# A change to a kernel

A Trainium2 kernel in raw Bass. Each change is traced through the code before it is run; then its result is given, and at the end why.

## The inputs

From the reference program:

~~~python
kernel_name = 'mk_gnn_preln_d4_gnn_r16_1c521f'
~~~

The reference program's inputs, by name, type and shape:

~~~text
x: float32 [3125, 256]
src: int32 [103125]
dst: int32 [103125]
edge_attr_18: float32 [103125, 18]
edge_attr_64: float32 [103125, 64]
edge_type_8: int32 [103125]
edge_weight: float32 [103125]
L0_gnn_Wqkv: float32 [256, 512]
L0_gnn_bqkv: float32 [512]
L0_gnn_Wk_rpe: float32 [18, 128]
L0_gnn_bk_rpe: float32 [128]
L0_gnn_Wq_rpe: float32 [18, 128]
L0_gnn_bq_rpe: float32 [128]
L1_gnn_Wq: float32 [256, 256]
L1_gnn_bq: float32 [256]
L1_gnn_Wk: float32 [256, 256]
L1_gnn_bk: float32 [256]
L1_gnn_Wv: float32 [256, 256]
L1_gnn_bv: float32 [256]
L1_gnn_We: float32 [64, 32]
L1_gnn_be: float32 [32]
L1_gnn_Wo: float32 [256, 256]
L1_gnn_bo: float32 [256]
L1_gnn_ln1_g: float32 [256]
L1_gnn_ln1_b: float32 [256]
L1_gnn_ln2_g: float32 [256]
L1_gnn_ln2_b: float32 [256]
L1_gnn_W1: float32 [256, 1024]
L1_gnn_b1: float32 [1024]
L1_gnn_W2: float32 [1024, 256]
L1_gnn_b2: float32 [256]
L1_gnn_alpha: float32 [1]
L1_gnn_beta: float32 [1]
L2_gnn_weight: float32 [8, 256, 256]
L2_gnn_gamma: float32 [256]
L2_gnn_beta: float32 [256]
L3_gnn_W: float32 [256, 256]
L3_gnn_attn_l: float32 [4, 64]
L3_gnn_attn_r: float32 [4, 64]
L3_gnn_bias: float32 [256]
~~~

## The kernel

This version passes the check below. Parts that the changes do not touch are left out, as marked.

~~~python
from contextlib import ExitStack, contextmanager
import concourse.bass as bass
from concourse import mybir
F32 = mybir.dt.float32
BF16 = mybir.dt.bfloat16
I32 = mybir.dt.int32
ALU = mybir.AluOpType
ACT = mybir.ActivationFunctionType
AX_X = mybir.AxisListType.X
P = 128
N, DIM, E = 3125, 256, 103125
BN = P - 2
NB = -(-N // BN)
NR = NB * BN
LAST = N - (NB - 1) * BN
# ... lines 16 to 20 left out
T = 856
STEPS = T // G
PAIRS = G // 2
# ... lines 24 to 34 left out
GROUP = 5
# ... lines 36 to 58 left out
            def sem(name):
                s = nc.alloc_semaphore(f"{label}_{name}")
                sems.append(s)
                return s
# ... lines 63 to 72 left out
def build_constants(nc, C):
    with phase(nc, "const") as ph:
        pool_step = ph.sem("pool_step")
        with ph.block() as block:
            @block.gpsimd
            def _(pool):
# ... lines 79 to 103 left out
                for i in range(2):
                    link(pool.memset(C.columns[:, 1, BN + i:BN + i + 1], float(BN + 1 - i)))
# ... lines 106 to 116 left out
def sort_all(nc, C, A, x, by_src, by_dst, projected, kv0, q0):
# ... lines 118 to 140 left out
    def fill_blank(eng, order):
        eng.dma_start(order.rec[0:EP].rearrange("(s p c) w -> p s (c w)", p=P, c=G),
                      order.blank[:].rearrange("p c w -> p (c w)").unsqueeze(1).to_broadcast([P, STEPS, G * order.width])
# ... lines 144 to 148 left out
    with phase(nc, "sort") as ph:
# ... lines 150 to 176 left out
        duo_hi = ph.sbuf("duo_hi", [1, STEPS])
        duo_lo = ph.sbuf("duo_lo", [1, STEPS])
# ... lines 179 to 219 left out
        with ph.block() as block:
# ... lines 221 to 251 left out
            def _(dve):
# ... lines 253 to 255 left out
                for i, K in enumerate(keys_of):
# ... lines 257 to 259 left out
                    link(dve, dve.scalar_tensor_tensor(out=lo_i[:], in0=hi_i[:], scalar=-float(BN), in1=K.key[:], op0=ALU.mult, op1=ALU.add))
# ... lines 261 to 278 left out
        def position_ones(dve, K, hi_out, lo_out, cols, ready):
            for out, digit, size in ((hi_out, K.hi_b, NB), (lo_out, K.lo_b, P)):
                dve.tensor_tensor(out, iota_twice[:, 0:size, :].unsqueeze(1).to_broadcast([P, HALF, size, 2]),
                                  digit[:, cols].rearrange("p (m i) -> p m i", i=2).unsqueeze(2).to_broadcast([P, HALF, size, 2]),
                                  ALU.is_equal).then_inc(ready, 1)
        def lay_out(dve, O, counts, done):
# ... lines 285 to 300 left out
            duo = duo_at[:].rearrange("o (s m) -> o m s", m=PAIRS)
# ... lines 302 to 310 left out
        with ph.block() as block:
# ... lines 312 to 341 left out
            def _(sp):
                full = (NB - 1) * BN
                sp.wait_ge(x_cleared, 2)
                sp.dma_start(x[0:BN, 0:NB - 1, :], A["x"][0:full].rearrange("(b p) w -> p b w", p=BN)).then_inc(x_in, 16)
# ... lines 346 to 367 left out
        def scatter(K, attr_dram, words, beside):
# ... lines 369 to 388 left out
            with ph.block() as block:
# ... lines 390 to 407 left out
                def _(pool):
                    pool.wait_ge(O.blanked, 16)
                    def body(j, b, ahead, tail):
                        pool.wait_ge(words_ready, at(j, b)(1, 1))
                        pool.wait_ge(attrs_in[b // 2], j * 16 + (32 if tail else 16))
                        for d in range(PAIRS):
                            pool.wait_ge(pos_ready, at(j, b)(PAIRS, d + 1))
# ... lines 415 to 422 left out
                def _(act):
# ... lines 424 to 444 left out
                    def body(j, b, ahead, tail):
                        n = at(j, b)
                        for d in range(PAIRS):
                            act.wait_ge(table_moved, n(PAIRS, d + 1))
                            act.wait_ge(looked_up, n(G, 2 * d))
                            act.copy(table[0:NB, (d + 1) % 2, :], ps[0:NB, TABLE, 0:P]).then_inc(table_ready, 1)
                            if ahead and d == 0:
                                if not opening(j, b, 1):
                                    act.wait_ge(pos_ready, n(PAIRS, 0))
# ... lines 454 to 462 left out
                def _(dve):
# ... lines 464 to 474 left out
                    def body(j, b, ahead, tail):
                        n, u = at(j, b), b % 2
                        for h in range(2):
                            dve.wait_ge(keys_ready, n(2, h + 1))
                            for c in range(4 * h, 4 * h + 4):
                                first, mates = (0, P) if c % 2 else (1, 0)
                                end = P * (c % 4) + P
                                last = dve.scalar_tensor_tensor(out=junk[:, c, 0:P + mates].rearrange("p (t e) -> p t e", e=P),
                                                                in0=ps[:, 4 + h, end - P - mates:end].rearrange("p (t e) -> p t e", e=P),
                                                                scalar=key_cur[:, u, c:c + 1], in1=earlier[:, first:2, :],
# ... lines 485 to 499 left out
                def _(pe):
# ... lines 501 to 512 left out
                    def keys(j, b, h, first=False):
                        pe.wait_ge(seg_ready, at(j, b)(1, 1))
                        if not first:
# ... lines 516 to 524 left out
                    def body(j, b, ahead, tail):
                        n, u = at(j, b), b % 2
                        pe.wait_ge(turned_copied, n(2, 2))
                        for d in range(PAIRS):
                            pe.wait_ge(table_ready, n(PAIRS, d + 1))
# ... lines 530 to 545 left out
                    pe.wait_ge(table_ready, PAIRS * ISTEPS + 1)
# ... lines 547 to 668 left out
        class SecondPass:
            @staticmethod
            def store(sp, j):
                sp.wait_ge(qkv_staged, j * 2 + 2)
                sp.sem_inc(stores_begun, 1)
                sp.dma_start(kv0[bass.ds(j * BN, BN), :], kv_row[0:BN, :]).then_inc(kv_stored, 16)
# ... lines 675 to 759 left out
            @block.sync
            def _(sp):
                with nc.allow_non_contiguous_dma(reason="one word per tile"):
                    for i, K in enumerate(keys_of):
                        O = K.order
                        seg_word = O.rec[0:EP].rearrange("(t q) w -> q t w", q=P)[:, :, O.words["seg"]]
                        whole = (TB - 1) * P
                        sp.dma_start(K.seg_head[:, 0:TB - 1], seg_word[0, 0:whole].rearrange("(k p) -> p k", p=P)).then_inc(head_in[i], 16)
                        sp.dma_start(K.seg_head[0:TLAST, TB - 1:TB], seg_word[0, whole:T].rearrange("(t o) -> t o", o=1)).then_inc(head_in[i], 16)
                        sp.dma_start(K.seg_prev[1:P, 0:1], seg_word[P - 1, 0:P - 1].rearrange("(t o) -> t o", o=1)).then_inc(head_in[i], 16)
                        sp.dma_start(K.seg_prev[:, 1:TB - 1], seg_word[P - 1, P - 1:whole - 1].rearrange("(k p) -> p k", p=P)).then_inc(head_in[i], 16)
                        sp.dma_start(K.seg_prev[0:TLAST, TB - 1:TB], seg_word[P - 1, whole - 1:T - 1].rearrange("(t o) -> t o", o=1)).then_inc(head_in[i], 16)
            @block.vector
            def _(dve):
                for i, K in enumerate(keys_of):
                    dve.wait_ge(head_in[i], 16 * 5)
                    dve.tensor_tensor(K.seg_prev[:], K.seg_prev[:], K.seg_head[:], ALU.is_equal).then_inc(cont_step, 1)
                    dve.wait_ge(cont_step, 2 * i + 1)
                    dve.tensor_tensor(K.order.cont_key[:], K.seg_prev[:], K.seg_head[:], ALU.mult).then_inc(cont_step, 1)
                for i, K in enumerate(keys_of):
                    dve.wait_ge(cont_rows, i + 1)
                    dve.tensor_copy(K.order.cont_all[:, 0:512], ps[:, 2 * i, :])
                    dve.tensor_copy(K.order.cont_all[:, 512:TB * P], ps[:, 2 * i + 1, 0:TB * P - 512])
            @block.tensor
            def _(pe):
                for i, K in enumerate(keys_of):
                    pe.wait_ge(cont_step, 2 * i + 2)
                    for k in range(TB):
                        last = pe.matmul(ps[:, 2 * i + k // 4, P * (k % 4):P * (k % 4) + P],
                                         K.order.cont_key[:, k:k + 1].to_broadcast([P, P]), C.ident[:], start=True, stop=True)
                    last.then_inc(cont_rows, 1)
class Consts:
    pass
def make_constants(nc, ctx):
    def sb(name, shape, dt=F32):
        return ctx.enter_context(nc.sbuf_tensor(name, shape, dt))
    C = Consts()
    C.psum = ctx.enter_context(nc.psum_tensor("banks", [P, 8, 512], F32))
    C.ident, C.ident_b = sb("ident", [P, P]), sb("ident_b", [P, P], BF16)
    C.lower, C.upper = sb("lower", [P, P]), sb("upper", [P, P])
    C.ones, C.to_next = sb("ones", [P, P]), sb("to_next", [P, P])
    C.zeros_b = sb("zeros_b", [P, P], BF16)
    C.iota, C.iota_i, C.iota_b = sb("iota", [P, P]), sb("iota_i", [P, P], I32), sb("iota_b", [P, P], BF16)
    C.columns, C.minus_p = sb("columns", [P, 2, P]), sb("minus_p", [P, 1])
    C.far_blank = sb("far_blank", [P, DIM + 2 * MOST_HEADS])
    C.far_blanked = nc.alloc_semaphore("far_blanked")
    return C
def make_order(nc, ctx, label, attrs, width, **words):
    def sb(name, shape, dt=F32):
        return ctx.enter_context(nc.sbuf_tensor(f"{label}_{name}", shape, dt))
    O = Order(label, attrs, width, **words)
    O.rec = nc.dram_tensor(f"{label}_records", (EP, width), F32, kind="Internal").ap()
    O.has_edges = sb("has_edges", [P, NB])
    O.duo_block = sb("duo_block", [1, STEPS], I32)
    O.cont_key, O.cont_all = sb("cont_key", [P, TB]), sb("cont_all", [P, TB * P])
    O.blank = sb("blank", [P, G, width])
    O.blanked = nc.alloc_semaphore(f"{label}_blanked")
    return O
def blocks_of(eng, O, j, b, bufs):
    word = eng.value_load(O.duo_block[0:1, bass.ds(j * bufs + b, 1)])
    return [((word >> (5 * m)) & 31).with_bounds(min_val=0, max_val=NB - 1) for m in range(PAIRS)]
def edge_layer(nc, C, L, label, tab, q, acc, weights):
    kind, H, O, koff = L.kind, L.heads, L.order, L.koff
    MW, OW, ps = L.msg_width, L.out_width, C.psum
    word0 = 0 if kind < 3 else O.attrs
    RW = O.width - word0
    seg, lo, idx = (O.words[w] - word0 for w in ("seg", "lo", "idx"))
    HG = G * H
    dh = DIM // H
    QW = L.q_width
    DU = {0: 2, 1: PAIRS, 3: 1}[kind]
    HOT = F32 if kind < 3 else BF16
    BANKS = (1, 2, 5)
    HALF_BANKS = (1, 3)
    LO_BANKS = {0: (5, 5), 1: (3, 3), 3: (3, 2)}[kind]
    SEG_BANK = {1: 0, 3: 5}.get(kind)
    SCORE_AT = (0, 2 * P) if kind == 0 else (4, P)
    EXP_AT = 3 * P if kind == 0 else 2 * P
# ... lines 838 to 844 stand in the diff
        return lambda k, o: j * (UNROLL * k) + (b * k + o)
    def size(j):
        return FINAL if isinstance(j, int) and j == ROUNDS - 1 else UNROLL
    def first_steps(j, b, n):
        return isinstance(j, int) and j * UNROLL + b < n
    def before(j, b, lag):
        if b >= lag:
            return j, b - lag
        return None if isinstance(j, int) and j == 0 else (j - 1, UNROLL + b - lag)
    def after(j, b, lead):
        if b + lead < size(j):
            return j, b + lead
        return None if isinstance(j, int) and j == ROUNDS - 1 else (j + 1, b + lead - UNROLL)
    def turn_of(j, b):
        return j * (UNROLL // BUFS) + b // BUFS
    def steps(eng, body):
        for j in repeated(eng, ROUNDS - 1):
            for b in range(UNROLL):
                body(j, b)
        for b in range(FINAL):
            body(ROUNDS - 1, b)
    def drained(body):
        for b in range(FINAL, FINAL + 3):
            body(ROUNDS - 1, b)
    def lagging(j, b, lag):
        if b < size(j):
            return before(j, b, lag)
        return (j, b - lag) if b - lag < FINAL else None
    with phase(nc, label) as ph:
        rec = ph.sbuf("rec", [P, UNROLL, G, RW])
        reci = rec[:].bitcast(I32)
        kv = ph.sbuf("kv", [P, BUFS, G, koff + OW])
        hot = ph.sbuf("hot", [P, 2, G, P])
        hot_t = ph.sbuf("hot_t", [P, 2, G, P], HOT)
        apart = ph.sbuf("apart", [P, G, P], BF16)
        off = ph.sbuf("off", [P, G, P], BF16)
        lo_b = ph.sbuf("lo_b", [P, G], BF16)
        tied = ph.sbuf("tied", [P, G])
        column = ph.sbuf("column", [P, 2, G])
        seg_wide = ph.sbuf("seg_wide", [P, G, H])
        pen = ph.sbuf("pen", [HG, 3, P + 1])
        run_max = ph.sbuf("run_max", [HG, P])
        seg_max = ph.sbuf("seg_max", [HG, P])
        last_max = ph.sbuf("last_max", [HG, P])
        below = ph.sbuf("below", [HG, P])
        expo = ph.sbuf("expo", [HG, P])
        score = ph.sbuf("score", [P, G, H])
        score_raw = ph.sbuf("score_raw", [P, G, H])
        pair_sums = ph.sbuf("pair_sums", [P, HELD, PAIRS, OW])
        if kind == 0:
            K = G // 2 * O.width
            w_attr = ph.sbuf("w_attr", [K, 2, 2 * QW])
            attr_t = ph.sbuf("attr_t", [K, 2, 2, P])
        if kind == 3:
            q_left = ph.sbuf("q_left", [P, NB, H])
            q_parts = ph.sbuf("q_parts", [P, NB, 3, H], BF16)
            right = ph.sbuf("right", [P, G, H])
        cleared = ph.sem("cleared")
        weights_in = ph.sem("weights_in")
        rec_in = [ph.sem(f"rec_in{i}") for i in range(UNROLL // LOAD)]
        gathered = [[ph.sem(f"gathered{b}{h}") for h in range(2)] for b in range(BUFS)]
        gathers_begun = ph.sem("gathers_begun")
        cols_ready = ph.sem("cols_ready")
        lo_rows = ph.sem("lo_rows")
        lo_apart = ph.sem("lo_apart")
        hot_t_ready = ph.sem("hot_t_ready")
        front_turned = ph.sem("front_turned")
        front_copied = ph.sem("front_copied")
        seg_turned = ph.sem("seg_turned")
        attrs_copied = ph.sem("attrs_copied")
        at_edges = ph.sem("at_edges")
        edges_used = ph.sem("edges_used")
        score_done = ph.sem("score_done")
        score_turned = ph.sem("score_turned")
        below_done = ph.sem("below_done")
        max_kept = ph.sem("max_kept")
        exp_done = ph.sem("exp_done")
        exp_turned = ph.sem("exp_turned")
        tail_copied = ph.sem("tail_copied")
        turns_begun = ph.sem("turns_begun")
        placed = ph.sem("placed")
        off_ready = ph.sem("off_ready")
        hot_ready = ph.sem("hot_ready")
        msg_done = ph.sem("msg_done")
        summed = ph.sem("summed")
        sums_copied = ph.sem("sums_copied")
        ends_out = ph.sem("ends_out")
        added = ph.sem("added")
        acc_kept = ph.sem("acc_kept")
        dve_set = ph.sem("dve_set")
        keyed = ph.sem("keyed")
        scanned = ph.sem("scanned")
        parts_ready = ph.sem("parts_ready")
        keyed_links = {0: 2, 1: 3, 3: 1}[kind]
        with ph.block() as block:
            @block.sync
            def _(sp):
                if kind == 0:
                    sp.wait_ge(cleared, 1)
                    for c in range(G // 2):
                        for i, (w, bias) in enumerate(weights):
                            r0 = c * O.width
                            cols = slice(i * QW, i * QW + QW)
                            sp.dma_start(w_attr[r0:r0 + O.attrs, c % 2, cols], w).then_inc(weights_in, 16)
                            r0 += O.words["one"]
                            sp.dma_start(w_attr[r0:r0 + 1, c % 2, cols], bias.rearrange("(o n) -> o n", o=1)).then_inc(weights_in, 16)
                records = O.rec.rearrange("(t p) w -> p t w", p=P)
                def body(j, b):
                    if b % LOAD:
                        return
                    some = min(LOAD, size(j) - b)
                    if not first_steps(j, b, UNROLL):
                        sp.wait_ge(score_done, at(j, b)(1, some) - UNROLL)
                    sp.dma_start(rec[:, b:b + some].rearrange("p s c w -> p (s c) w"),
                                 records[:, bass.ds(j * (UNROLL * G) + b * G, some * G), word0:O.width]).then_inc(rec_in[b // LOAD], 16)
                steps(sp, body)
            @block.gpsimd
            def _(pool):
                if kind == 0:
                    pool.memset(w_attr[:], 0.0).then_inc(cleared, 1)
                def body(j, b):
                    r = b % BUFS
                    pool.wait_ge(rec_in[b // LOAD], j * 16 + 16)
                    for c in range(G):
                        if c % 4 == 0:
                            if not first_steps(j, b, BUFS):
                                pool.wait_ge(summed, at(j, b)(PAIRS, c // 2 + 2) - BUFS * PAIRS)
                            pool.sem_inc(gathers_begun, 1)
                        pool.indirect_dma_start(kv[:, r, c, 0:koff + DIM], None, tab,
                                                bass.IndirectOffsetOnAxis(ap=reci[:, b, c, idx:idx + 1], axis=0)
                                                ).then_inc(gathered[r][c // 4], 16)
                steps(pool, body)
            @block.tensor
            def _(pe):
                if kind == 0:
                    pe.wait_ge(weights_in, 16 * 16)
                if kind == 3:
                    pe.wait_ge(parts_ready, 5)
                def spread_lo(j, b, h):
                    n = at(j, b)
                    if h == 0:
                        pe.wait_ge(cols_ready, n(1, 1))
                    if kind < 3:
                        pe.wait_ge(lo_apart, n(2, h))
                    elif not first_steps(j, b, 1):
                        pe.wait_ge(lo_apart, n(2, h) - 1)
                    for c in range(4):
                        last = pe.matmul(ps[:, LO_BANKS[h], P * c:P * c + P], lo_b[:, 4 * h + c:4 * h + c + 1].to_broadcast([P, P]),
                                         C.ident_b[:], start=True, stop=True)
                    last.then_inc(lo_rows, 1)
                def front(j, b):
                    n = at(j, b)
                    spread_lo(j, b, 0)
                    if kind == 3:
                        spread_lo(j, b, 1)
                    if kind == 0:
                        pe.wait_ge(attrs_copied, n(1, 0))
                        if not first_steps(j, b, 3):
                            pe.wait_ge(below_done, n(1, 1) - 3)
                            pe.wait_ge(tail_copied, n(1, 1) - 3)
                        for u in range(2):
                            last = pe.transpose(ps[0:K, 0, P * u:P * u + P],
                                                rec[:, b, 4 * u:4 * u + 4, :].rearrange("p c w -> p (c w)"), C.ident[:])
                        last.then_inc(front_turned, 1)
                        return
                    pe.wait_ge(front_copied, n(1, 0))
                    if kind == 1 and not first_steps(j, b, 3):
                        pe.wait_ge(tail_copied, n(1, 1) - 3)
                    pe.matmul(ps[0:HG, SEG_BANK, 0:P], seg_wide[:].rearrange("p g h -> p (g h)"), C.to_next[:],
                              start=True, stop=True).then_inc(front_turned, 1)
                def turn_seg(j, b):
                    n = at(j, b)
                    pe.wait_ge(front_copied, n(1, 0))
                    if not first_steps(j, b, 4):
                        pe.wait_ge(sums_copied, n(PAIRS, 1) - 3 * PAIRS)
                    pe.matmul(ps[0:HG, 6, OW:OW + P], seg_wide[:].rearrange("p g h -> p (g h)"), C.to_next[:],
                              start=True, stop=True).then_inc(seg_turned, 1)
                def expand_half(j, b, h):
                    n = at(j, b)
                    blocks = blocks_of(pe, O, j, b, UNROLL)
                    first = HALF_BANKS[h]
                    if not first_steps(j, b, 1):
                        pe.wait_ge(edges_used, n(2, h) - 1)
                    pe.wait_ge(attrs_copied, n(1, 1))
                    for i in range(2):
                        mine = slice(K // 2 * i, K // 2 * i + K // 2)
                        pe.matmul(ps[:, first + i, :], attr_t[mine, b % 2, h, :], w_attr[mine].rearrange("k c w -> k (c w)"),
                                  start=True, stop=False, skip_group_check=True)
                    pe.wait_ge(hot_t_ready, n(2, h + 1))
                    for i in range(2):
                        rows = q[:, bass.ds(blocks[2 * h + i], 1), :].rearrange("p o w -> p (o w)")
                        for c in range(2):
                            last = pe.matmul(ps[:, first + i, 2 * QW * c + QW:2 * QW * c + 2 * QW], hot_t[:, b % 2, 4 * h + 2 * i + c, :], rows,
                                             start=False, stop=(c == 1), skip_group_check=True)
                    last.then_inc(at_edges, 1)
                def expand(j, b, pairs):
                    n = at(j, b)
                    blocks = blocks_of(pe, O, j, b, UNROLL)
# ... lines 1043 to 1050 left out
                    for m in pairs:
                        bank = BANKS[(PAIRS * b + m) % 3]
                        out = ps[:, bank, :].rearrange("p (c w) -> p c w", c=2)
                        rows = q[:, bass.ds(blocks[m], 1), :].rearrange("p o w -> p (o w)")
                        if not (isinstance(j, int) and j == 0 and PAIRS * b + m < 3):
                            pe.wait_ge(edges_used, n(PAIRS, m) - 2)
# ... lines 1057 to 1061 left out
                def turn_scores(j, b):
# ... lines 1063 to 1067 left out
                    if not first_steps(j, b, 1):
# ... lines 1069 to 1074 left out
                def turn_back(j, b):
# ... lines 1076 to 1081 left out
                    if not first_steps(j, b, 1):
                        pe.wait_ge(tail_copied, n(1, 0))
                    if kind == 0 and not first_steps(j, b, 1):
                        pe.wait_ge(sums_copied, n(PAIRS, 2) - PAIRS)
# ... lines 1086 to 1089 left out
                def sums(j, b, h):
# ... lines 1091 to 1095 left out
                    for m in (2 * h, 2 * h + 1):
# ... lines 1097 to 1100 left out
                        if not (first_steps(j, b, 1) and m < 2):
                            pe.wait_ge(sums_copied, n(PAIRS, m) - 1)
# ... lines 1103 to 1107 left out
                def with_past(j, b, m):
                    n = at(j, b)
                    block = blocks_of(pe, O, j, b, UNROLL)[m]
                    if not (first_steps(j, b, 1) and m == 0):
                        pe.wait_ge(acc_kept, n(PAIRS, m))
                    pe.matmul(ps[:, 6 + m % 2, 0:OW], C.ident[0:BN, :],
                              acc[0:BN, bass.ds(block, 1), :].rearrange("p o w -> p (o w)"), start=False, stop=True).then_inc(summed, 1)
# ... lines 1115 to 1124 left out
                def body(j, b):
                    inside = b < size(j)
# ... lines 1127 to 1156 left out
                def body_by_halves(j, b):
                    inside = b < size(j)
# ... lines 1159 to 1177 left out
                def body_by_heads(j, b):
                    inside = b < size(j)
# ... lines 1180 to 1182 left out
                        turn_scores(*older)
                    if oldest:
                        sums(*oldest, 0)
                    if ahead:
                        expand(*ahead, None)
                    if beyond:
                        front(*beyond)
                    if older:
                        if oldest:
                            pe.wait_ge(msg_done, at(*oldest)(2, 2))
                        turn_back(*older)
                    if oldest:
                        sums(*oldest, 1)
                if kind == 0:
                    body = body_by_halves
                if kind == 3:
                    body = body_by_heads
                steps(pe, body)
                drained(body)
            @block.scalar
            def _(act):
                ends_rows = C.ends[0:T, 0:OW].rearrange("(i q) w -> q i w", q=2)
                def columns(j, b):
                    act.wait_ge(rec_in[b // LOAD], j * 16 + 16)
                    act.copy(lo_b[:], rec[:, b, :, lo])
                    act.copy(seg_wide[:], rec[:, b, :, seg:seg + 1].to_broadcast([P, G, H])).then_inc(cols_ready, 1)
                def part(j, b, h):
                    act.wait_ge(lo_rows, at(j, b)(2, h + 1))
                    act.activation(apart[:, 4 * h:4 * h + 4, :], ps[:, LO_BANKS[h], :].rearrange("p (c e) -> p c e", c=4), ACT.Abs,
                                   bias=C.minus_p[:]).then_inc(lo_apart, 1)
                def hot_rows(j, b, h):
                    n = at(j, b)
                    if not first_steps(j, b, 2):
                        act.wait_ge(at_edges, n(DU, 0) - DU)
                    act.wait_ge(lo_apart, n(2, h + 1))
                    act.activation(hot_t[:, b % 2, 4 * h:4 * h + 4, :], apart[:, 4 * h:4 * h + 4, :], ACT.Relu, bias=1.0, scale=-1.0
                                   ).then_inc(hot_t_ready, 1)
                def front(j, b):
                    n = at(j, b)
                    act.wait_ge(front_turned, n(1, 1))
                    if kind == 0:
                        if not first_steps(j, b, 2):
                            act.wait_ge(at_edges, n(DU, 0) - DU)
                        act.copy(attr_t[:, b % 2], ps[0:K, 0, 0:2 * P].rearrange("k (h e) -> k h e", h=2)).then_inc(attrs_copied, 1)
                        return
                    if not first_steps(j, b, 3):
                        act.wait_ge(max_kept, n(1, 0) - 2)
                    act.mul(pen[:, b % 3, 1:P], ps[0:HG, SEG_BANK, 1:P], BIG).then_inc(front_copied, 1)
                def penalties(j, b):
                    n = at(j, b)
                    act.wait_ge(seg_turned, n(1, 1))
                    if not first_steps(j, b, 3):
                        act.wait_ge(max_kept, n(1, 0) - 2)
                    act.mul(pen[:, b % 3, 1:P], ps[0:HG, 6, OW + 1:OW + P], BIG).then_inc(front_copied, 1)
                def one_hot(j, b, between=None):
                    n = at(j, b)
                    act.wait_ge(placed, n(2, 2))
                    for c in range(G):
                        last = act.activation(off[:, c, :], C.columns[:, c % 2, :], ACT.Abs, bias=column[:, b % 2, c:c + 1], scale=-1.0)
                    last.then_inc(off_ready, 1)
                    if between:
                        move_sums(*between, (2,))
                    if not first_steps(j, b, 2):
                        act.wait_ge(summed, n(PAIRS, 0) - PAIRS)
                    act.wait_ge(off_ready, n(1, 1))
                    act.activation(hot[:, b % 2], off[:], ACT.Relu, bias=1.0, scale=-1.0).then_inc(hot_ready, 1)
                def exponentials(j, b):
                    act.wait_ge(below_done, at(j, b)(1, 1))
                    act.activation(expo[:], below[:], ACT.Exp).then_inc(exp_done, 1)
                def tails(j, b):
                    act.wait_ge(exp_turned, at(j, b)(1, 1))
                    if kind == 0:
                        r = b % BUFS
                        act.copy(kv[:, r, :, koff + DIM:koff + MW], ps[:, 0, EXP_AT:EXP_AT + HG].rearrange("p (c h) -> p c h", c=G))
                        act.copy(kv[:, r, :, koff + MW:koff + OW], ps[:, 7, OW:OW + HG].rearrange("p (c h) -> p c h", c=G)
                                 ).then_inc(tail_copied, 1)
                        return
                    act.copy(kv[:, b % BUFS, :, koff + DIM:koff + OW].rearrange("p c (i h) -> p i c h", i=2),
# ... lines 1261 to 1268 stand in the diff
                        if kind == 1:
                            act.copy(acc[:, bass.ds(blocks[m], 1), :].rearrange("p o w -> p (o w)"), ps[:, 6 + m % 2, 0:OW]
                                     ).then_inc(acc_kept, 1)
                            act.copy(pair_sums[ENDS:P, b % HELD, m, :], ps[ENDS:P, 6 + m % 2, 0:OW]).then_inc(sums_copied, 1)
                            continue
# ... lines 1274 to 1284 stand in the diff
                    part(0, 0, h)
                front(0, 0)
                if kind == 0:
                    penalties(0, 0)
                for h in range(2):
                    hot_rows(0, 0, h)
                columns(0, 1)
                def body(j, b):
                    inside = b < size(j)
                    older, oldest = lagging(j, b, 1), lagging(j, b, 2)
                    ahead, beyond = (after(j, b, 1), after(j, b, 2)) if inside else (None, None)
                    if ahead:
                        part(*ahead, 0)
                        if kind == 3:
                            part(*ahead, 1)
                        front(*ahead)
                        hot_rows(*ahead, 0)
                        if kind == 3:
                            hot_rows(*ahead, 1)
                    if older:
                        exponentials(*older)
                    if oldest:
                        move_sums(*oldest, (0, 1))
                    if ahead and kind < 3:
                        part(*ahead, 1)
                        if kind == 0:
                            penalties(*ahead)
                        hot_rows(*ahead, 1)
                    if beyond:
                        columns(*beyond)
                    if older and kind < 3:
                        tails(*older)
                    if older:
                        one_hot(*older, oldest if kind == 1 else None)
                    elif oldest and kind == 1:
                        move_sums(*oldest, (2,))
                    if older and kind == 3:
                        tails(*older)
                    if oldest:
# ... lines 1324 to 1330 stand in the diff
                dve.memset(pen[:], -BIG).then_inc(dve_set, 1)
                dve.wait_ge(dve_set, 2)
                if kind == 3:
                    made = [0]
                    def split(ins):
                        made[0] += 1
                        ins.then_inc(parts_ready, 1)
                        dve.wait_ge(parts_ready, made[0])
                    split(dve.tensor_copy(q_parts[:, :, 0, :], q[:]))
                    split(dve.tensor_tensor(q_left[:], q[:], q_parts[:, :, 0, :], ALU.subtract))
                    split(dve.tensor_copy(q_parts[:, :, 1, :], q_left[:]))
                    split(dve.tensor_tensor(q_left[:], q_left[:], q_parts[:, :, 1, :], ALU.subtract))
                    split(dve.tensor_copy(q_parts[:, :, 2, :], q_left[:]))
                def tie(j, b):
                    n = at(j, b)
                    dve.tensor_tensor(tied[:], rec[:, b, :, seg], O.cont_all[:, bass.ds(n(G, 0), G)], ALU.is_equal).then_inc(placed, 1)
                def place(j, b):
                    n = at(j, b)
                    if not first_steps(j, b, 2):
                        dve.wait_ge(off_ready, n(1, 0) - 1)
                    dve.wait_ge(placed, n(2, 1))
                    dve.scalar_tensor_tensor(out=column[:, b % 2, :], in0=tied[:], scalar=float(BN), in1=rec[:, b, :, lo],
                                             op0=ALU.mult, op1=ALU.max).then_inc(placed, 1)
                def scan(j, b, beside):
                    n = at(j, b)
                    behind = pen[:, b % 3]
                    dve.wait_ge(score_turned, n(1, 1))
                    dve.wait_ge(front_copied, n(1, 1))
                    bank, c0 = SCORE_AT
                    sc_t = ps[0:HG, bank, c0:c0 + P]
                    dve.tensor_tensor_scan(run_max[:], behind[:, 0:P], sc_t, -BIG, ALU.add, ALU.max).then_inc(scanned, 1)
                    if beside:
                        tie(*beside)
                    dve.wait_ge(scanned, n(2, 1))
                    dve.tensor_tensor_scan(seg_max[:, ::-1], behind[:, 1:P + 1][:, ::-1], run_max[:, ::-1], -BIG,
                                           ALU.add, ALU.max).then_inc(scanned, 1)
                    if beside:
                        place(*beside)
                    dve.wait_ge(scanned, n(2, 2))
                    dve.wait_ge(exp_turned, n(1, 0))
                    dve.tensor_tensor(below[:], sc_t, seg_max[:], ALU.subtract).then_inc(below_done, 1)
                    dve.scalar_tensor_tensor(out=last_max[:], in0=behind[:, 1:P + 1], scalar=0.0, in1=seg_max[:],
                                             op0=ALU.is_lt, op1=ALU.mult).then_inc(max_kept, 1)
                def add_sums(j, b, blocks, m):
                    n = at(j, b)
                    dve.wait_ge(sums_copied, n(PAIRS, m + 1))
                    if not (first_steps(j, b, 1) and m == 0):
                        dve.wait_ge(added, n(PAIRS, m))
                    rows = acc[:, bass.ds(blocks[m], 1), :].rearrange("p o w -> p (o w)")
                    dve.tensor_tensor(rows, pair_sums[:, b % HELD, m, :], rows, ALU.add).then_inc(added, 1)
                def weigh(j, b, h):
                    if h == 0:
                        dve.wait_ge(tail_copied, at(j, b)(1, 1))
                    t, r = slice(4 * h, 4 * h + 4), b % BUFS
                    v4 = kv[:, r, t, koff:koff + DIM].rearrange("p c (h d) -> p c h d", h=H)
                    exps = kv[:, r, t, koff + DIM:koff + MW]
                    if kind == 3:
                        exps = ps[:, 0, 2 * P:2 * P + HG].rearrange("p (c h) -> p c h", h=H)[:, t]
                    dve.tensor_tensor(v4, v4, bc(exps, dh), ALU.mult).then_inc(msg_done, 1)
                def bank_of(b, m):
                    return ps[:, BANKS[(PAIRS * b + m) % 3], :].rearrange("p (c w) -> p c w", c=2)
                def half_of(h):
                    first = HALF_BANKS[h]
                    return ps[:, first:first + 2, :].rearrange("p k (c w) -> p (k c) w", c=2)
                def key_half(j, b, h):
                    n, r = at(j, b), b % BUFS
                    if kind == 3 and h == 0:
                        dve.wait_ge(at_edges, n(1, 1))
                        dve.tensor_reduce(right[:], ps[:, 1, 0:3 * HG].rearrange("p (g i h) -> p g h i", g=G, i=3), AX_X, ALU.add
                                          ).then_inc(edges_used, 1)
                    dve.wait_ge(gathered[r][h], turn_of(j, b) * 64 + 64)
                    if kind == 0:
                        k4 = kv[:, r, 4 * h:4 * h + 4, 0:QW]
                        dve.wait_ge(at_edges, n(2, h + 1))
                        dve.tensor_tensor(k4, half_of(h)[:, :, 0:QW], k4, ALU.add).then_inc(keyed, 1)
                    if kind == 1:
                        t = slice(4 * h, 4 * h + 4)
                        k4 = kv[:, r, t, 0:QW].rearrange("p c (h d) -> p c h d", h=H)
                        ep = rec[:, b, t, 0:dh].unsqueeze(2).to_broadcast([P, 4, H, dh])
                        dve.tensor_tensor(k4, k4, ep, ALU.add).then_inc(keyed, 1)
                def multiply_half(j, b, h):
# ... lines 1412 to 1417 left out
                    for m in (2 * h, 2 * h + 1):
                        k2 = kv[:, r, 2 * m:2 * m + 2, 0:QW]
                        dve.wait_ge(at_edges, n(PAIRS, m + 1))
# ... lines 1421 to 1448 left out
                def body(j, b):
                    inside = b < size(j)
# ... lines 1451 to 1457 left out
                    blocks = blocks_of(dve, O, *gone, UNROLL) if gone else None
# ... lines 1459 to 1489 left out
def relation_sums(nc, C, O, label, tab, acc):
# ... lines 1491 to 1494 left out
    BUFS = BUFS2
    UNROLL = 2 * BUFS
# ... lines 1497 to 1499 left out
    ROUNDS = -(-STEPS // UNROLL)
    FINAL = STEPS - (ROUNDS - 1) * UNROLL
    def at(j, b):
        return lambda k, o: j * (UNROLL * k) + (b * k + o)
    def opening(j, b, n):
        return isinstance(j, int) and j * UNROLL + b < n
    def turn_of(j, b):
        return j * (UNROLL // BUFS) + b // BUFS
    def steps(eng, body):
        for j in repeated(eng, ROUNDS - 1):
            for b in range(UNROLL):
                body(j, b, (j, b + 1) if b < UNROLL - 1 else (j + 1, 0))
# ... lines 1512 to 1515 left out
    with phase(nc, label) as ph:
        rec = ph.sbuf("rec", [P, UNROLL, G, RW])
# ... lines 1518 to 1521 left out
        rec_in = [ph.sem(f"rec_in{i}") for i in range(UNROLL // LOAD)]
# ... lines 1523 to 1527 left out
        with ph.block() as block:
            @block.sync
            def _(sp):
                records = O.rec.rearrange("(t p) w -> p t w", p=P)
                def body(j, b, ahead):
                    if b % LOAD:
                        return
                    some = min(LOAD, (FINAL if isinstance(j, int) and j == ROUNDS - 1 else UNROLL) - b)
                    if not opening(j, b, UNROLL):
                        sp.wait_ge(step_summed, at(j, b)(1, some) - UNROLL)
                    sp.dma_start(rec[:, b:b + some].rearrange("p s c w -> p (s c) w"),
                                 records[:, bass.ds(j * (UNROLL * G) + b * G, some * G), word0:O.width]).then_inc(rec_in[b // LOAD], 16)
# ... lines 1540 to 1554 left out
            def _(pe):
                def body(j, b, ahead):
                    n = at(j, b)
                    if not opening(j, b, SETS):
                        pe.wait_ge(added, n(PAIRS, 0) - (SETS - 1) * PAIRS)
                    pe.wait_ge(hot_ready, n(1, 1))
                    for m in range(PAIRS):
# ... lines 1562 to 1569 left out
            def _(dve):
# ... lines 1571 to 1582 left out
                def body(j, b, ahead):
                    n = at(j, b)
                    beyond = None
                    if ahead:
                        beyond = (ahead[0], ahead[1] + 1) if ahead[1] < UNROLL - 1 else (ahead[0] + 1, 0)
                        if isinstance(beyond[0], int) and beyond[0] * UNROLL + beyond[1] >= STEPS:
# ... lines 1589 to 1591 left out
                    blocks = blocks_of(dve, O, j, b, UNROLL)
                    dve.wait_ge(step_summed, n(1, 1))
                    for m in range(PAIRS):
                        if not (opening(j, b, 1) and m == 0):
                            dve.wait_ge(added, n(PAIRS, m))
# ... lines 1597 to 1599 left out
class Parts:
    def __init__(self, ph, L, far_dram):
        H, OW = L.heads, L.out_width
# ... lines 1603 to 1667 left out
def load_parts(sp, S):
    sp.wait_ge(S.far_out, 16 * TB)
    sp.wait_ge(S.far_cleared, 1)
    for g in range(GROUPS):
        rows = S.far_dram[GROUP * g * BN:GROUP * (g + 1) * BN, :]
        sp.dma_start(S.far[0:BN, group_of(g), :], rows.rearrange("(b p) w -> p b w", p=BN)).then_inc(S.far_in, 16)
# ... lines 1674 to 1742 left out
def split_parts(nc, C, L, ph, S, beside=Alone):
    H, O, MW, OW, ps = L.heads, L.order, L.msg_width, L.out_width, C.psum
    dh = DIM // H
    with ph.block() as block:
# ... lines 1747 to 1783 left out
        def _(dve):
# ... lines 1785 to 1793 left out
            for i in range(TB):
                first = same_column(i, i)
                dve.tensor_scalar(S.same[:, first:first + TB - i, :].rearrange("p k e -> p (k e)"), O.cont_all[:, P * i:TB * P],
# ... lines 1797 to 1848 left out
def join_and_project(nc, C, L, label, far_dram, home, x, tables, x_kept, h_kept, ln, weights, key_bias, q_scale, heads):
# ... lines 1850 to 1853 left out
    with phase(nc, label) as ph:
# ... lines 1855 to 1927 left out
        with ph.block() as block:
# ... lines 1929 to 1939 left out
            def _(sp):
                for b in range(NB):
                    sp.wait_ge(staged, b + 1)
                    sp.dma_start(tables[b * BN:b * BN + BN, :], stage[0:BN, b % 3, :]).then_inc(stored[b % 3], 16)
# ... lines 1944 to 2055 left out
def join_and_forward(nc, C, L, label, far_dram, home, x, rel, x_kept, h_kept, out_w, out_b, alpha_dram, ln, w1, b1, w2, b2, beta_dram, rel_w):
# ... lines 2057 to 2066 left out
    with phase(nc, label) as ph:
# ... lines 2068 to 2146 left out
        with ph.block() as block:
# ... lines 2148 to 2170 left out
            def _(sp):
# ... lines 2172 to 2174 left out
                for g in range(GROUPS):
# ... lines 2176 to 2179 left out
                    for b in members(g):
                        for c in range(CHUNKS):
                            n = CHUNKS * b + c
                            sp.wait_ge(staged, n + 1)
                            sp.dma_start(rel[b * BN:b * BN + BN, CHUNK * c:CHUNK * c + CHUNK], stage[0:BN, n % SLOTS, :]).then_inc(stored[n % SLOTS], 16)
# ... lines 2185 to 2187 left out
            def _(pe):
# ... lines 2189 to 2247 left out
                for stage_name, g in stages_of_forward():
                    first, last_block = GROUP * g, GROUP * g + GROUP - 1
                    if stage_name == "out":
# ... lines 2251 to 2254 left out
                        t = turn_out(first)
# ... lines 2256 to 2260 left out
                    elif stage_name == "forward":
                        if g == 0:
                            pe.wait_ge(weights_scaled, 6)
                        t = turn_forward(first)
                        ahead = turn_forward(first + 1)
                        banks_free()
                        hide(first, t)
# ... lines 2268 to 2273 left out
                    elif stage_name == "tables":
                        if g == 0:
                            pe.wait_ge(relations_in, 16 * R)
                        t = turn_tables(first)
# ... lines 2278 to 2283 left out
            def _(act):
# ... lines 2285 to 2316 left out
                for stage_name, g in stages_of_forward():
                    first, last_block = GROUP * g, GROUP * g + GROUP - 1
                    if stage_name == "out":
                        for b in members(g):
                            copy_turned(out_done, b + 1)
                        if g:
                            norm_x(first - GROUP)
                            norm_x(first - GROUP + 1)
                        if g < 3:
                            roots(act, M1, g)
                    elif stage_name == "forward":
                        if g == 0:
                            act.wait_ge(bias_ready, 1)
                            norm_y(first)
                            norm_y(first + 1)
                        copy_turned(hidden_mult, 2 * first + 2)
                        copy_turned(hidden_mult, 2 * first + 4)
                        norm_y(first + 2)
# ... lines 2335 to 2341 left out
                        if g == GROUPS - 1:
                            norm_x(first)
                            norm_x(first + 1)
                    elif stage_name == "tables":
                        copy_turned(chunk_done, CHUNKS * first + CHUNKS)
                        for b in members(g):
# ... lines 2348 to 2352 left out
                            if b == first and 3 <= g + 1 < GROUPS:
                                roots(act, M1, g + 1)
                            if b == first + 1 and g + 1 < GROUPS:
# ... lines 2356 to 2383 left out
def batch_norm_and_tables(nc, C, label, agg, x, right, feat, gamma_dram, beta_dram, w_dram, att_l_dram, att_r_dram):
# ... lines 2385 to 2389 left out
    with phase(nc, label) as ph:
# ... lines 2391 to 2434 left out
        with ph.block() as block:
# ... lines 2436 to 2445 left out
            def _(sp):
# ... lines 2447 to 2452 left out
                for b in range(NB):
                    sp.wait_ge(staged, b + 1)
                    sp.dma_start(feat[b * BN:b * BN + BN, :], stage[0:BN, b % 3, 0:H + DIM]).then_inc(stored[b % 3], 16)
# ... lines 2456 to 2458 left out
            def _(pe):
                pe.wait_ge(masked, 1)
                for b in range(NB):
                    last = pe.matmul(ps[:, SUM, 0:DIM], C.ones[0:BN, :], agg[0:BN, b, :], start=(b == 0), stop=(b == NB - 1))
                last.then_inc(summed, 1)
                for g in range(GROUPS):
                    pe.wait_ge(squared, g + 1)
                    for b in members(g):
                        last = pe.matmul(ps[:, SQUARES, 0:DIM], C.ones[0:BN, :], square[0:BN, b, :], start=(b == 0), stop=(b == NB - 1))
# ... lines 2468 to 2590 left out
def combine(nc, C, L, label, far_dram, home, target, bias_dram, out):
    O = L.order
    with phase(nc, label) as ph:
# ... lines 2594 to 2611 left out
        with ph.block() as block:
            @block.sync
            def _(sp):
                for g in range(GROUPS):
                    b0, blocks = g * GROUP, GROUP - (g == GROUPS - 1)
                    sp.wait_ge(x_added, 4 * g + 4)
                    sp.dma_start(out[b0 * BN:(b0 + blocks) * BN].rearrange("(b p) w -> p b w", p=BN), target[0:BN, b0:b0 + blocks, :]
                                 ).then_inc(stored, 16)
                sp.dma_start(out[(NB - 1) * BN:N], target[0:LAST, NB - 1, :]).then_inc(stored, 16)
# ... lines 2621 to 2700 left out
~~~

## The check

Each version is built for the chip and then run in the instruction-level simulator with its race detector on. The run must end, and the outputs must be finite and agree with the reference within bounds. A version can fail by a data race, a semaphore race, a deadlock, NaN or inf, wrong values, a read of memory that it has not written, or a refusal by the build. The simulator fills memory that was never written with NaN and refuses most reads of bytes that still belong to an earlier tile.

## Change 1, to the kernel above

~~~diff
--- before.py
+++ after.py
@@ -838,7 +838,7 @@
     UNROLL = 12
     LOAD = 4
     ENDS = 96
-    HELD = 4
+    HELD, STORED = 4, 2
     ROUNDS = -(-STEPS // UNROLL)
     FINAL = STEPS - (ROUNDS - 1) * UNROLL
     def at(j, b):
@@ -1261,8 +1261,8 @@
                              ps[:, 0, 2 * P:2 * P + 2 * HG].rearrange("p (i c h) -> p i c h", i=2, c=G)).then_inc(tail_copied, 1)
                 def move_sums(j, b, pairs):
                     n = at(j, b)
-                    if 0 in pairs and b % HELD == 0:
-                        act.wait_ge(ends_out, j * (UNROLL // HELD * 16) + b // HELD * 16)
+                    if 0 in pairs and b % STORED == 0 and not first_steps(j, b, HELD):
+                        act.wait_ge(ends_out, (j * (UNROLL // STORED) + b // STORED - 1) * 16)
                     blocks = blocks_of(act, O, j, b, UNROLL) if kind == 1 else None
                     for m in pairs:
                         act.wait_ge(summed, n(PAIRS, m + 1))
@@ -1274,11 +1274,12 @@
                         if not first_steps(j, b, 1):
                             act.wait_ge(added, n(PAIRS, m) - (PAIRS - 1))
                         act.copy(pair_sums[:, b % HELD, m, :], ps[:, 6 + m % 2, 0:OW]).then_inc(sums_copied, 1)
-                    if PAIRS - 1 in pairs and (b % HELD == HELD - 1 or b == size(j) - 1):
-                        held = b % HELD + 1
+                    if PAIRS - 1 in pairs and (b % STORED == STORED - 1 or b == size(j) - 1):
+                        held = b % STORED + 1
+                        first = b % HELD + 1 - held
                         act.wait_ge(sums_copied, n(PAIRS, PAIRS))
                         act.dma_start(ends_rows[:, bass.ds(at(j, b + 1 - held)(PAIRS, 0), held * PAIRS), :],
-                                      pair_sums[BN:P, 0:held].rearrange("p s m w -> p (s m) w")).then_inc(ends_out, 16)
+                                      pair_sums[BN:P, first:first + held].rearrange("p s m w -> p (s m) w")).then_inc(ends_out, 16)
                 act.wait_ge(dve_set, 2)
                 columns(0, 0)
                 for h in range(2):
@@ -1324,7 +1325,7 @@
                         move_sums(*oldest, (3,) if kind == 1 else (2, 3))
                 steps(act, body)
                 drained(body)
-                act.wait_ge(ends_out, -(-STEPS // HELD) * 16)
+                act.wait_ge(ends_out, -(-STEPS // STORED) * 16)
             @block.vector
             def _(dve):
                 dve.memset(acc[:], 0.0).then_inc(dve_set, 1)
~~~

### Trace

1. The hunks, in diff order.
 - Hunk 1: `HELD = 4` becomes `HELD, STORED = 4, 2`. `pair_sums` keeps its four step slots.
 - Hunk 2: in `move_sums` the wait on `ends_out` now occurs when `b % STORED == 0`, is skipped for the first `HELD` steps, and has a target one store lower.
 - Hunk 3: the store condition uses `STORED`. `held` counts at most 2, and the source becomes `pair_sums[BN:P, first:first + held]`. The destination is `ends_rows`, a DRAM view, and the semaphore is still the single `ends_out`.
 - Hunk 4: the closing wait becomes `-(-STEPS // STORED) * 16`.

2. Constants. `T = 856`. `G` is not printed, but `gathered[r][c // 4]` with two halves and `turn_of(j, b) * 64 + 64` gives four gathers per half, so G = 8 and PAIRS = 4. STEPS = 107. With UNROLL = 12, ROUNDS = 9 and FINAL = 107 - 96 = 11. `pair_sums` is `[P, HELD, PAIRS, OW]`, unchanged, so no space question arises.

3. Hunk 1: does `HELD` still agree everywhere? The ACT copies write `pair_sums[:, b % HELD, m, :]`, and `add_sums` reads `pair_sums[:, b % HELD, m, :]`. Both still use a ring of four. `STORED` is defined in the same function before `move_sums` uses it. This closes.

4. Hunk 3, indices: which slots does each store take?
 - Step 1: `held = 2`, `first = 1 + 1 - 2 = 0`, slots 0 and 1, destination row `at(j, 0)(4, 0) = 0`, 8 rows.
 - Step 3: `first = 3 + 1 - 2 = 2`, slots 2 and 3, destination rows 8 to 15.
 - Step 5: `b % HELD = 1`, slots 0 and 1 again, rows 16 to 23.
 - Step 11 of a full round: slots 2 and 3.
 - Last round, step 10: `b % STORED = 0` and `b == size(j) - 1`, so `held = 1`, `first = 2 + 1 - 1 = 2`. Step 10 writes slot 10 % 4 = 2, the same slot.
 UNROLL is a multiple of four, so the ring is continuous over rounds. The DRAM rows are disjoint between stores, and the last reaches row 106*4 + 3 = 427, inside 856/2 = 428. Indexing is right.

5. Does the store see complete data? `act.wait_ge(sums_copied, n(PAIRS, PAIRS))` precedes the DMA and covers all four copies of step b, and by the same in-order ACT copies those of step b - 1. For kind 1, pair 2 goes through `one_hot` or the `elif`, and pair 3 comes in the later call `(3,)`, which contains `PAIRS - 1`. So the store is issued after all pairs. This is closed.

6. Hunk 4: number of stores. Eight full rounds give 8 * 6 = 48. The last gives stores at b = 1, 3, 5, 7, 9, 10, which is 6. The total is 54, and ceil(107 / 2) = 54, so the last wait is 864. It waits for every increment ever issued on `ends_out`, so no surplus increment can fill it. The end is reachable and exact.

7. Hunk 2: are the targets reachable? In round 0, steps 0 and 2 have no wait, since `first_steps(j, b, HELD)` holds and slots 0 to 3 are fresh. Step 4 waits for (0 + 2 - 1) * 16 = 16, step 6 for 32, step 10 for 64. In round 1, step 0 waits for (6 + 0 - 1) * 16 = 80, while six stores (96) have been issued. A round index `j - 1` from `before` with b = 10 gives a positive target as well. In the last round, step 10 waits for (48 + 5 - 1) * 16 = 832, with 53 stores issued. Nothing hangs.

8. Does the target 16 at step 4 actually prove that store 1 has landed? ACT's order is: store 1 after step 1 (`.then_inc(ends_out, 16)`), store 2 after step 3 (`.then_inc(ends_out, 16)`), then `act.wait_ge(ends_out, 16)` in the call `move_sums(*oldest, (0, 1))` for step 4. No wait between store 1 and store 2 asks for store 1: step 2 used to share its group's earlier wait and now is skipped by `first_steps`. So both stores may be in flight and both raise the same semaphore.

9. Can increments of store 2 fill the count? The Trainium skill's page on DMA states that completion is not FIFO per issuing engine, and that when two DMAs in flight share one semaphore the wait can pass before the earlier one has landed. ACT issues by the hardware path, where the engines unused by a transfer are credited at once. The source is `pair_sums[BN:P, ...]`, two partitions (126 and 127), and the destination view has `q = 2` as its leading dim, so k is at most 2. Each store then posts at least 14 immediately: 14 + 14 = 28, already above 16, while neither store need have moved its data.

10. Is there another line that orders store 1 before the rewrite of slot 0? The copy `act.copy(pair_sums[:, b % HELD, m, :], ...)` at step 4 waits for `summed` and, for kinds 0 and 3, `added`. `added` is incremented by the vector engine after reading `pair_sums`, not by the store. `sums_copied` comes from ACT itself. None of them depends on `ends_out`. So the shared semaphore is the only guard on the rewritten partitions 126 and 127.

11. A middle trip shows the same. Round 1, step 0 waits for 80 with stores 5 and 6 possibly open. The earlier wait, at step 10 of round 0, asked for 64 with five stores issued. At each wait after the fourth step one newer store is outstanding whose increments can meet the target. The old target, `j * (UNROLL // HELD * 16) + b // HELD * 16`, equalled every increment issued so far and thus had no such mixture.

12. Elsewhere in the same code the in-flight slots have their own semaphores: `rec_in[b // LOAD]`, `gathered[r][h]`, `stored[b % 3]`. `ends_out` is a single `ph.sem("ends_out")`, so no per-slot split rescues this.

13. Weighing. Indices, counts and operands hold. The fault is a partial-count wait on a semaphore that two outstanding DMAs raise. It is present by construction at step 4 of the first edge layer that runs. A consequent overwrite of slots 0 and 1 under a still-reading store depends on timing and lies behind that wait. The forecast is a semaphore race, with the data race on `pair_sums` as the second possibility.

Verdict before the run: it fails with a semaphore race (chance of passing: 8 in 100).

### Result

The version failed with a semaphore race.

~~~text
SemaphoreRace: Activation (I-52755) waits for semaphore $141 edges0_ends_out >= 16, which can be met by Activation (I-52644) (incremented it to 16) and also by Activation (I-52742) (incremented it to 32): on hardware the wait may pass after either.
~~~

## Trying a fix

Steps 8 to 11 found this: semaphore $141, `edges0_ends_out >= 16`, can be met by I-52644 (to 16) or I-52742 (to 32), both Activation stores. Each pair of `pair_sums` slots needs its own semaphore, so that every wait counts all the increments issued on it.

~~~diff
--- before.py
+++ after.py
@@ -929,5 +929,5 @@
         summed = ph.sem("summed")
         sums_copied = ph.sem("sums_copied")
-        ends_out = ph.sem("ends_out")
+        ends_out = [ph.sem(f"ends_out{i}") for i in range(HELD // STORED)]
         added = ph.sem("added")
         acc_kept = ph.sem("acc_kept")
@@ -1263,5 +1263,5 @@
                     n = at(j, b)
                     if 0 in pairs and b % STORED == 0 and not first_steps(j, b, HELD):
-                        act.wait_ge(ends_out, (j * (UNROLL // STORED) + b // STORED - 1) * 16)
+                        act.wait_ge(ends_out[b // STORED % 2], j * (UNROLL // HELD * 16) + b // HELD * 16)
                     blocks = blocks_of(act, O, j, b, UNROLL) if kind == 1 else None
                     for m in pairs:
@@ -1280,5 +1280,5 @@
                         act.wait_ge(sums_copied, n(PAIRS, PAIRS))
                         act.dma_start(ends_rows[:, bass.ds(at(j, b + 1 - held)(PAIRS, 0), held * PAIRS), :],
-                                      pair_sums[BN:P, first:first + held].rearrange("p s m w -> p (s m) w")).then_inc(ends_out, 16)
+                                      pair_sums[BN:P, first:first + held].rearrange("p s m w -> p (s m) w")).then_inc(ends_out[b // STORED % 2], 16)
                 act.wait_ge(dve_set, 2)
                 columns(0, 0)
@@ -1326,5 +1326,6 @@
                 steps(act, body)
                 drained(body)
-                act.wait_ge(ends_out, -(-STEPS // STORED) * 16)
+                for i in range(HELD // STORED):
+                    act.wait_ge(ends_out[i], -(-(STEPS - i * STORED) // HELD) * 16)
             @block.vector
             def _(dve):
~~~

A full round puts three stores on each semaphore. Step 4 waits for 16 on the first, and the next store there comes after that wait, so no later increment can stand in. Step 10 of round 0 waits for 32 on the second, after two stores. Both final targets are 27 * 16, which makes 54 stores. One more semaphore per edge layer is needed, and a left-out use of `ends_out` would break the build; both risks look small. Chance of passing: 92 in 100.

The patched version passed the check.

The patched version passed, which bears out the split into two semaphores and its counts; it was not run on a chip. The patch cures the fault and gives up no part of the change: a store still starts every two steps and the one before it may stay open. The literal in `b // STORED % 2` fits only while `HELD // STORED` is 2. The run tests the four edits together, so none is proven alone.

## Why change 1 failed

The rule is in the Trainium skill's DMA page: two DMAs in flight that share one semaphore can fill each other's count. Before the change each wait asked for every increment issued so far on `ends_out`, so nothing could be mixed.

A chip may be harmed: both stores span two partitions, so at most two engines carry each, and the step 4 copy could overwrite slot 0 under store 1. That corruption was not run.

The trace in hindsight. The forecast was right, and steps 8 to 10 decided it. The message settles the question of step 8. The counts of steps 6 and 7 hold on a recount: 48 + 6 = 54 stores, final target 864, targets 16, 80 and 832 at the trips tested. The data race on `pair_sums` that step 13 ranked second was not reported. The patched version closes that too, because the wait on `ends_out[b // STORED % 2]` asks for every increment issued so far on that semaphore, so the slots about to be rewritten are stored.

To carry over. When a change lets a second DMA start before the first is waited for, look at each increment that a wait on their shared semaphore does not count. It is safe if it is ordered after that wait, or after the increments that the wait counts. If neither holds, the cures are separate semaphores, a wait that orders them, or a target that counts every increment issued so far.
